# A change to a kernel

A Trainium2 kernel in raw Bass. Each change is traced through the code before it is run; then its result is given, and at the end why.

## The inputs

From the reference program:

~~~python
kernel_name = 'mk_vit_tower_d1_tok_img1024_r4_4b0058'
~~~

The reference program's inputs, by name, type and shape:

~~~text
x: float32 [16, 64, 256, 4]
L0_tok_Wq_w: float32 [64, 64]
L0_tok_Wq_b: float32 [64]
L0_tok_Wk_w: float32 [64, 64]
L0_tok_Wk_b: float32 [64]
L0_tok_Wv_w: float32 [64, 64]
L0_tok_Wv_b: float32 [64]
L0_tok_w_bias: float32 [256, 256]
L0_tok_out_w: float32 [256, 256]
L0_tok_out_b: float32 [256]
L0_tok_ln_g: float32 [256]
L0_tok_ln_b: float32 [256]
L0_tok_local_mask: bool [256, 256]
L0_attn_Wq: float32 [256, 256]
L0_attn_Wk: float32 [256, 256]
L0_attn_Wv: float32 [256, 256]
L0_attn_norm_w: float32 [8, 32]
L0_attn_Wo: float32 [256, 256]
L0_attn_bo: float32 [256]
L0_attn_diff_weight: float32 []
L0_ffn_clip_x: float32 [1]
L0_ffn_clip_down: float32 [1]
L0_ffn_w_gate: float32 [704, 256]
L0_ffn_w_up: float32 [704, 256]
L0_ffn_w_down: float32 [256, 704]
~~~

## The kernel

This version passes the check below. Parts that the changes do not touch are left out, as marked.

~~~python
from contextlib import ExitStack
import concourse.bass as bass
from concourse import mybir
ALU = mybir.AluOpType
ACT = mybir.ActivationFunctionType
AX = mybir.AxisListType
F32 = mybir.dt.float32
BF16 = mybir.dt.bfloat16
U8 = mybir.dt.uint8
I32 = mybir.dt.int32
P = 128
NB = 16
L = 256
# ... lines 14 to 24 left out
I = 704
NI = (I + P - 1) // P
HALVES = (0, NI // 2)
ROWS = [min(P, I - P * t) for t in range(NI)]
CH = 512
NC = NB * L // CH
TT = CH // P
# ... lines 32 to 60 left out
        before = self.past[-2] if len(self.past) > 1 else None
# ... lines 62 to 146 left out
def build(nc, xt, xn, wa, ba, ob, wbt, maskt, outw, lng, lnb, wq, wk, wv, wo, nw, bo, dwt,
          clipx, clipd, wg, wu, wd, out):
    scr = nc.dram_tensor("split_scratch", [2, 2, P, NPAIR, NG * L], BF16, kind="Internal").ap()
    with ExitStack() as keep:
# ... lines 151 to 179 left out
        S = {n: sem(n) for n in """max_rounded max_split row_copied k_exp q_exp ekv_ready numden_done y_ready out_done
            xnb_ready h0_ready ln_stats ln_padded ln_powered ln_rstd xhat_ready h1_scaled h1_ready ln2_stats ln2_padded ln2_powered ln2_rstd x1_ready
            h1_kept x1T_done x1T_copied qk_done qk_high qk_rest qk_middle qk_split scratch_written v_done
            v_copied ring_filled ring_drained scores_done exp_done av_done pair_ready sums_done osum_read combined oT_done squared
            meansq_read rms_ready wo_done h2_ready ln3_stats ln3_padded ln3_powered ln3_rstd x2_ready x2T_done x2T_copied
            amax_ready vector_chain""".split()}
        s_stack = [[sem(f"stacks_loaded_g{g}_{p}") for p in range(2)] for g in range(NG)]
        s_passed = sem("passed")
        F = {n: sem("ffn_" + n) for n in """constants inverse_ready top_ready top_turned top_found top_spread scale_ready
            x_magic x_floor xq_ready gate_done up_done silu_done ups_ready even_ready odd_ready hid_max chain
# ... lines 190 to 195 left out
        with ExitStack() as work:
# ... lines 197 to 282 left out
            tiles = [[(t, r) for t, r in enumerate(ROWS)], [(t, r) for t, r in enumerate(ROWS)],
                     [(t, P) for t in range(NK)]]
            turns = []
            for t in range(NI):
                for k in range(NK):
                    turns.append((2, quoted[2][:, k, t * P:t * P + ROWS[t]], P, ROWS[t],
                                  wdt[0:ROWS[t], t, k * P:(k + 1) * P]))
            for n, wt in ((0, wgt), (1, wut)):
                for t in range(NI):
                    for k in range(NK):
                        turns.append((n, quoted[n][0:ROWS[t], t, k * P:(k + 1) * P], ROWS[t], P,
                                      wt[:, k, t * P:t * P + ROWS[t]]))
            with nc.Block() as block:
                @block.sync
                def _(sp):
# ... lines 298 to 329 left out
                    for n, w in ((0, wg), (1, wu)):
                        sp.dma_start(raw[n][:, 0:NI - 1, :], rows(w[0:P * (NI - 1), :])).then_inc(s_wf[n], 16)
                        sp.dma_start(raw[n][0:ROWS[-1], NI - 1, :], w[P * (NI - 1):I, :]).then_inc(s_wf[n], 16)
# ... lines 333 to 403 left out
                def _(pe):
# ... lines 405 to 408 left out
                    def turn_weights(m):
                        pe.wait_ge(s_id, 6)
                        for n in range(m * NI * NK, (m + 1) * NI * NK):
                            _, src, rows, cols, dst = turns[n]
# ... lines 413 to 416 left out
                            nc.tensor.transpose(qt[n % 4][0:cols, 0:rows], src, identh[0:rows, 0:rows]).then_inc(s_wt, 1)
# ... lines 418 to 446 left out
                    def half(r):
                        return slice(r * FD, (r + 1) * FD)
                    def keys_values(ring, b):
# ... lines 450 to 455 left out
                        for h in range(NK):
                            for t in range(NT):
                                for r in range(2):
                                    c = (h * NT + t) * 2 * FD
                                    last = mm(rg[:, r, c:c + 2 * FD].rearrange("p (w c) -> p w c", w=2),
                                              xts[half(r), par, h, t * P:(t + 1) * P], wqkv[half(r), 0:2, half(r)])
                                    if h == NK - 1 and t == NT - 1:
                                        last.then_inc(S["ring_filled"], 1)
                    def queries(ring, b):
# ... lines 465 to 468 left out
                        for h in range(NK):
                            for r in range(2):
                                last = mm(rg[half(h), r, 0:L], wqkv[half(r), 2, half(r)], xts[half(r), par, h, :])
                                if h == NK - 1:
                                    last.then_inc(S["ring_filled"], 1)
                    def scores(b, u):
# ... lines 475 to 481 left out
                        for half in range(2):
                            if b[0] is not None or 16 * b[1] + 2 * u + half - 1 > 0:
                                pe.wait_ge(S["exp_done"], at(b, 16, 2 * u + half - 1))
                            for j in range(2):
                                m = slot(g, (2 * half + j) * 2 + i)
                                last = mm(ex[:, half, j * L:(j + 1) * L],
# ... lines 488 to 998 left out
                    pe.wait_ge(F["constants"], 2)
# ... lines 1000 to 1007 left out
                def _(act):
# ... lines 1009 to 1016 left out
                    def copies(m):
                        for n in range(m * NI * NK + 1, (m + 1) * NI * NK, 2):
                            _, _, rows, cols, dst = turns[n]
                            act.wait_ge(s_wt, n + 1)
                            nc.scalar.activation(dst, qt[n % 4][0:cols, 0:rows], ACT.Copy).then_inc(s_wc[1], 1)
# ... lines 1022 to 1027 left out
                    def exponentials(b, u):
                        for half in range(2):
                            act.wait_ge(S["scores_done"], at(b, 16, 2 * u + half + 1))
                            if half == 0 and (b[0] is not None or 8 * b[1] + u >= 4):
                                act.wait_ge(S["av_done"], at(b, 8, u - 3))
                                act.wait_ge(S["pair_ready"], at(b, 4, u // 2 - 1))
                            nc.scalar.activation(pr[:, u % 4, 2 * half:2 * half + 2, :], ex[:, half, :], ACT.Exp,
# ... lines 1035 to 1282 left out
                    act.wait_ge(F["constants"], 2)
                    nc.scalar.activation(first[:], magic[:], ACT.Silu)
                @block.vector
                def _(ve):
# ... lines 1287 to 1313 left out
                    def copy(n):
                        _, _, rows, cols, dst = turns[n]
                        ve.wait_ge(s_wt, n + 1)
                        nc.vector.tensor_copy(dst, qt[n % 4][0:cols, 0:rows]).then_inc(s_wc[0], 1)
# ... lines 1318 to 1659 left out
                    ve.wait_ge(S["x2T_copied"], CH // L)
                    nc.vector.tensor_scalar(x2t[:, :, 0:CH], x2t[:, :, 0:CH], inv[:, 0:1], MAGIC, ALU.mult, ALU.add
# ... lines 1662 to 1664 left out
                def _(pool):
# ... lines 1666 to 1676 left out
                    nc.gpsimd.memset(magic[:], MAGIC).then_inc(F["constants"], 1)
                    nc.gpsimd.memset(row[:], 1.0).then_inc(F["constants"], 1)
# ... lines 1679 to 1855 left out
                        pair_sum(B[13], 1)
                        scales_of(0, B[15], "ln")
                        split_max(ring, B[13], 1)
                        first_affine(B[15])
                        scales_of(1, B[15], "ln2")
                        scales_of(2, B[12], "ln3")
                        pair_sum(B[13], 2)
                        split_max(ring, B[14], 0)
                        low_part(B[15], 0)
                        low_part(B[15], 1)
                        pair_sum(B[13], 3)
                        split_max(ring, B[14], 1)
                        join(B[13], 0)
                        pair_sum(B[14], 0)
                        join(B[13], 1)
                        pair_sum(B[14], 1)
                        split_max(ring, B[15], 0)
                        pair_sum(B[14], 2)
                        join(B[14], 0)
                        root_mean_square(B[13])
                        pair_sum(B[14], 3)
                        split_max(ring, B[15], 1)
                        pair_sum(B[15], 0)
                        scales_of(2, B[13], "ln3")
                        join(B[14], 1)
                        pair_sum(B[15], 1)
                        pair_sum(B[15], 2)
                        pair_sum(B[15], 3)
                        keep(B[15])
                        join(B[15], 0)
                        join(B[15], 1)
                        root_mean_square(B[14])
                        root_mean_square(B[15])
                        scales_of(2, B[14], "ln3")
                        scales_of(2, B[15], "ln3")
                    schedule(pool, head, tick, tail)
        with ExitStack() as ffn:
            def sb(name, shape, dt=F32):
                return ffn.enter_context(nc.sbuf_tensor(name, shape, dt))
            hid = sb("hid", [P, NI, NB * L])
            xq = sb("xq", [P, NK, NB * L], BF16)
            sil = sb("sil", [P, 3, CH])
            ups = sb("ups", [P, NI // 2, CH])
            hmx = sb("hmx", [P, 2, NC])
            sda = sb("sda", [P, NK])
            x2flat = x2t[:].rearrange("p k l -> p (k l)")
            hq = x2flat[:, 0:NI * CH].bitcast(BF16).rearrange("p (s t l) -> p s t l", s=2, t=NI)
            ob = x2flat[:, NI * CH:NI * CH + 2 * TT * E].rearrange("p (s t e) -> p s t e", s=2, t=TT)
            dts = x2flat[:, NI * CH + 2 * TT * E:NI * CH + 2 * TT * E + 2 * NK * CH].rearrange(
                "p (s k l) -> p s k l", s=2, k=NK)
            banks = ffn.enter_context(nc.psum_tensor("banks", [P, 8, 512], F32))
            gup = banks[:, 0:6, :].rearrange("p (s n) l -> p s n l", n=2)
            turned, spread = banks[0:1, 6, 0:P], banks[:, 7, 0:1]
            dnt = [banks[:, 2 * par:2 * par + 2, :] for par in range(2)]
            dnp = [banks[:, 4 + 2 * par:6 + 2 * par, :] for par in range(2)]
            hrows = hall[:].rearrange("p b t e -> p (b t) e")
            orows = out.rearrange("(n p) e -> p n e", p=P)
            s_outp = [sem("out_written0"), sem("out_written1")]
            def ntile(c, t):
                return c * NI + t
            def of(c, t):
                if t < 0:
                    c, t = c - 1, t + NI
                return c * (NI // 2) + t // 2 + 1
            def made(eng, c, t):
                eng.wait_ge(F["odd_ready" if t % 2 else "even_ready"], of(c, t))
            def cols(c):
                return slice(c * CH, (c + 1) * CH)
            with nc.Block() as block:
                @block.gpsimd
                def _(pool):
                    nc.gpsimd.memset(hid[ROWS[-1]:P, NI - 1, cols(0)], 0.0).then_inc(F["constants"], 1)
                    def round_x(c):
                        v = x2t[:, :, cols(c)]
                        nc.gpsimd.tensor_scalar(v, v, inv[:, 0:1], MAGIC, ALU.mult, ALU.add).then_inc(F["x_magic"], 1)
                    pool.wait_ge(F["x_magic"], 2)
                    pool.wait_ge(F["constants"], 3)
                    for c in range(NC):
                        for t in range(1, NI, 2):
                            r = ROWS[t]
# ... lines 1936 to 1945 stand in the diff
                def _(act):
                    act.wait_ge(F["inverse_ready"], 1)
                    v = x2t[:, :, cols(1)]
                    nc.scalar.activation(v, v, ACT.Identity, bias=magic[:], scale=inv[:, 0:1]
                                         ).then_inc(F["x_magic"], 1)
                    act.wait_ge(F["scale_ready"], 1)
                    for c in range(NC):
                        for t in range(NI):
                            r = ROWS[t]
                            act.wait_ge(F["gate_done"], ntile(c, t) + 1)
                            if c > 0 or t >= 3:
                                made(act, c, t - 3)
                            nc.scalar.activation(sil[0:r, t % 3, :], gup[0:r, t % 3, 0, :], ACT.Silu,
                                                 scale=sga[0:r, 0, t:t + 1]).then_inc(F["silu_done"], 1)
                            if t % 2:
                                act.wait_ge(F["up_done"], ntile(c, t) + 1)
                                if c > 0:
                                    made(act, c - 1, t)
                                nc.scalar.activation(ups[0:r, t // 2, :], gup[0:r, t % 3, 1, :], ACT.Copy,
                                                     scale=sga[0:r, 1, t:t + 1]).then_inc(F["ups_ready"], 1)
                    def hid_magic(v, s):
                        nc.scalar.activation(v, v, ACT.Identity, bias=magic[:], scale=inv[:, 1:2]).then_inc(s, 1)
                    def scale_down(c):
                        act.wait_ge(F["down_done"], c + 1)
                        if c >= 2:
                            act.wait_ge(F["down_turned"], c - 1)
                        for k in range(NK):
                            last = nc.scalar.activation(dts[:, c % 2, k, :], dnt[c % 2][:, k, :], ACT.Copy,
                                                        scale=sda[:, k:k + 1])
                        last.then_inc(F["scaled"], 1)
                    act.wait_ge(F["inverse_ready"], 2)
                    for t in range(1, NI):
                        hid_magic(hid[:, t, cols(0)], F["tile_magic"])
                    for a in HALVES:
                        hid_magic(hid[:, a:a + NI // 2, cols(1)], F["tile_magic"])
                    hid_magic(hid[:, :, cols(2)], F["rest_magic"])
                    act.wait_ge(F["scale_ready"], 2)
                    for c in range(NC):
                        scale_down(c)
                        if c + 3 < NC:
                            hid_magic(hid[:, :, cols(c + 3)], F["rest_magic"])
                @block.vector
                def _(ve):
                    done = [1]
                    def link(ins):
                        done[0] += 1
                        ins.then_inc(F["chain"], 1)
                        ve.wait_ge(F["chain"], done[0])
                    def quantise(c):
                        ve.wait_ge(F["x_magic"], c + 1)
                        nc.vector.tensor_scalar(xq[:, :, cols(c)], x2t[:, :, cols(c)], MAGIC - QMAX - 1.0, MAGIC,
                                                ALU.max, ALU.subtract).then_inc(F["x_floor"], 1)
                        ve.wait_ge(F["x_floor"], c + 1)
                        nc.vector.tensor_scalar(xq[:, :, cols(c)], xq[:, :, cols(c)], QMAX, None, ALU.min
# ... lines 2000 to 2006 stand in the diff
                        nc.vector.tensor_reduce(hmx[:, half, c:c + 1], hid[:, t:t + NI // 2, cols(c)], AX.XY, ALU.max,
                                                apply_absolute_value=True).then_inc(F["hid_max"], 1)
                    quantise(0)
                    for c in range(NC):
                        for t in range(0, NI, 2):
                            r = ROWS[t]
                            ve.wait_ge(F["up_done"], ntile(c, t) + 1)
                            ve.wait_ge(F["silu_done"], ntile(c, t) + 1)
                            nc.vector.scalar_tensor_tensor(hid[0:r, t, cols(c)], gup[0:r, t % 3, 1, :],
                                                           sga[0:r, 1, t:t + 1], sil[0:r, t % 3, :],
                                                           ALU.mult, ALU.mult).then_inc(F["even_ready"], 1)
                            if t == 0 and c < NC - 1:
                                quantise(c + 1)
                            if t == 2 and c > 0:
                                largest(c - 1, 1)
                            if t == 4:
                                largest(c, 0)
                    largest(NC - 1, 1)
                    ve.wait_ge(F["hid_max"], 2 * NC)
                    nc.vector.tensor_reduce(top[:, 1:2], hmx[:], AX.XY, ALU.max).then_inc(F["top_ready"], 1)
                    ve.wait_ge(F["top_turned"], 2)
                    nc.vector.tensor_reduce(lead[:, 1:2], turned, AX.X, ALU.max).then_inc(F["top_found"], 1)
                    ve.wait_ge(F["top_spread"], 2)
                    link(nc.vector.tensor_scalar(scl[:, 1:2], spread, sig[:, 1:2], 1.0 / QMAX, ALU.mult, ALU.mult))
                    nc.vector.reciprocal(inv[:, 1:2], scl[:, 1:2]).then_inc(F["inverse_ready"], 1)
                    def clamped(v, h, n):
                        nc.vector.tensor_scalar(h, v, MAGIC - QMAX - 1.0, MAGIC, ALU.max, ALU.subtract
                                                ).then_inc(F["tile_floor"], 1)
                        ve.wait_ge(F["tile_floor"], n)
                        nc.vector.tensor_scalar(h, h, QMAX, None, ALU.min).then_inc(F["tile_ready"], 1)
                    def hid_tile(t):
                        v = hid[:, t, cols(0)]
                        if t == 0:
                            ve.wait_ge(F["inverse_ready"], 2)
                            link(nc.vector.tensor_scalar(v, v, inv[:, 1:2], MAGIC, ALU.mult, ALU.add))
                        else:
                            ve.wait_ge(F["tile_magic"], t)
                        clamped(v, hq[:, 0, t], t + 1)
                    def hid_half(n):
                        a = HALVES[n]
                        ve.wait_ge(F["tile_magic"], NI + n)
                        clamped(hid[:, a:a + NI // 2, cols(1)], hq[:, 1, a:a + NI // 2], NI + n + 1)
                    for t in range(NI):
                        hid_tile(t)
                    nc.vector.tensor_scalar(sda[:], swd[:], scl[:, 1:2], None, ALU.mult).then_inc(F["scale_ready"], 1)
                    def hid_quantise(c):
                        ve.wait_ge(F["down_done"], c - 1)
                        ve.wait_ge(F["rest_magic"], c - 1)
                        nc.vector.tensor_scalar(hq[:, c % 2], hid[:, :, cols(c)], MAGIC - QMAX - 1.0, MAGIC,
                                                ALU.max, ALU.subtract).then_inc(F["first_clamp"], 1)
                        ve.wait_ge(F["first_clamp"], c - 1)
                        nc.vector.tensor_scalar(hq[:, c % 2], hq[:, c % 2], QMAX, None, ALU.min).then_inc(F["hq_ready"], 1)
                    def finish(c):
                        ve.wait_ge(F["down_turned"], c + 1)
                        if c >= 2:
                            ve.wait_ge(s_outp[c % 2], c // 2 * 16)
                        nc.vector.tensor_tensor(ob[:, c % 2], dnp[c % 2].rearrange("p n (t e) -> p (n t) e", e=E),
                                                hrows[:, c * TT:(c + 1) * TT, :], ALU.add).then_inc(F["out_ready"], 1)
                    for n in range(len(HALVES)):
                        hid_half(n)
                    for c in range(NC):
                        if c + 2 < NC:
                            hid_quantise(c + 2)
                        finish(c)
                @block.tensor
                def _(pe):
                    for _ in range(4):
                        nc.tensor.matmul(gup[:, 0, 0, :], wgt[:, 0, 0:P], wgt[:, 0, 0:L * 2], start=True, stop=True)
                    for c in range(NC):
                        pe.wait_ge(F["xq_ready"], c + 1)
                        for t in range(NI):
                            r = ROWS[t]
                            for n, w, s in ((0, wgt, "gate_done"), (1, wut, "up_done")):
                                if c > 0 or t >= 3:
                                    if n == 0:
                                        pe.wait_ge(F["silu_done"], ntile(c, t) - 2)
                                    elif (t - 3) % 2:
                                        pe.wait_ge(F["ups_ready"], of(c, t - 3))
                                    else:
                                        made(pe, c, t - 3)
                                for k in range(NK):
                                    last_mm = nc.tensor.matmul(gup[0:r, t % 3, n, :], w[:, k, t * P:t * P + r],
                                                               xq[:, k, cols(c)], start=k == 0, stop=k == NK - 1)
                                last_mm.then_inc(F[s], 1)
                    def warm(n):
                        for _ in range(n):
                            nc.tensor.matmul(gup[:, 0, 0, :], wgt[:, 0, 0:P], xq[:, 0, cols(0)], start=True, stop=True)
                    pe.wait_ge(F["ups_ready"], of(NC - 1, 3))
                    pe.wait_ge(F["silu_done"], ntile(NC - 1, 3) + 1)
# ... lines 2096 to 2102 left out
                    def down_tiles(c):
                        for t in range(NI):
                            r = ROWS[t]
# ... lines 2106 to 2113 left out
                    def down(c):
                        pe.wait_ge(F["hq_ready"], c - 1)
                        pe.wait_ge(F["scaled"], c - 1)
                        for k in range(NK):
                            for t in range(NI):
                                r = ROWS[t]
# ... lines 2120 to 2135 left out
                    for c in range(2, NC):
                        down(c)
                        turn_down(c - 1)
                    turn_down(NC - 1)
                @block.sync
                def _(sp):
                    for c in range(NC):
                        sp.wait_ge(F["out_ready"], c + 1)
                        sp.dma_start(orows[:, c * TT:(c + 1) * TT, :], ob[:, c % 2]).then_inc(s_outp[c % 2], 16)
                    for par in range(2):
                        sp.wait_ge(s_outp[par], NC // 2 * 16)
# ... lines 2147 to 2180 left out
~~~

## The check

Each version is built for the chip and then run in the instruction-level simulator with its race detector on. The run must end, and the outputs must be finite and agree with the reference within bounds. A version can fail by a data race, a semaphore race, a deadlock, NaN or inf, wrong values, a read of memory that it has not written, or a refusal by the build. The simulator fills memory that was never written with NaN and refuses most reads of bytes that still belong to an earlier tile.

## Change 1, to the kernel above

~~~diff
--- before.py
+++ after.py
@@ -1936,10 +1936,10 @@
                             pool.wait_ge(F["ups_ready"], of(c, t))
                             nc.gpsimd.tensor_tensor(hid[0:r, t, cols(c)], ups[0:r, t // 2, :],
                                                     sil[0:r, t % 3, :], ALU.mult).then_inc(F["odd_ready"], 1)
-                            if c == 0 and t == 1:
-                                pool.wait_ge(F["odd_ready"], 1)
-                                nc.gpsimd.memset(hid[ROWS[-1]:P, NI - 1, CH:], 0.0).then_inc(F["constants"], 1)
-                                pool.wait_ge(F["constants"], 4)
+                            if c < NC - 1 and t == 3:
+                                made(pool, c, 3)
+                                nc.gpsimd.memset(hid[ROWS[-1]:P, NI - 1, cols(c + 1)], 0.0).then_inc(F["constants"], 1)
+                                pool.wait_ge(F["constants"], 4 + c)
                             if c < NC - 2 and t == 1:
                                 round_x(c + 2)
                 @block.scalar
@@ -2000,7 +2000,7 @@
                                                 ).then_inc(F["xq_ready"], 1)
                     def largest(c, half):
                         t = half * NI // 2
-                        if c < 2:
+                        if half:
                             ve.wait_ge(F["constants"], 3 + c)
                         made(ve, c, t + NI // 2 - 2)
                         made(ve, c, t + NI // 2 - 1)
~~~

### Trace

1. Hunks in order.
   - Hunk 1 (pool, `F["odd_ready"]`, `F["constants"]`, `hid`): the single memset of `hid[64:128, 5, CH:]` after c=0, t=1, with its waits (odd_ready 1, constants 4), goes. A memset of one 512-column chunk, `cols(c + 1)`, after t=3 of c=0..6 comes in, with `made(pool, c, 3)` before it and a wait for `constants` 4+c after it.
   - Hunk 2 (vector, `largest`): the wait for `constants` 3+c, formerly made in both halves for c<2, is now made for half 1 in every c.

2. Sizes. I=704 gives NI=6 and ROWS=[128,128,128,128,128,64]. CH=512 and NC=4096/512=8. The pad is partitions 64..127 of tile 5.

3. Is every pad column still written? `cols(0)` is set before the loop. c=0 writes columns 512..1023, c=3 writes `cols(4)`, and c=6 writes `cols(7)`, 3584..4095. The condition `c < NC - 1` stops at 6. Chunks 0..7 are all covered, each once.

4. Can `made(pool, c, 3)` hang? It waits for odd_ready at `of(c, 3)` = 3c+1+1 = 3c+2. Pool has issued t=1,3,5 of each earlier c (3c increments) and then t=1 and t=3, so 3c+2. For c=0 that is 2, for c=3 it is 11, for c=6 it is 20. All these producers stand ahead of the wait on the same queue, and they need only `ups_ready` and silu, which do not depend on the new memset. The count is met.

5. Does the `constants` count match? Magic, row and the first pad memset make 3, and `pool.wait_ge(F["constants"], 3)` precedes the loop. c=0 raises it to 4 and waits 4+0=4. c=3 raises it to 7 and waits 7. c=6 raises it to 10 and waits 10. Every new increment follows a completed wait on the one before, so a value names one set of increments. The earlier consumers printed wait for 2 and remain satisfied.

6. Does vector wait for the right memset? `largest(c, 1)` reads `hid[:, 3:6, cols(c)]`. Chunk c is cleared in trip c-1, giving 3+c. c=0 waits 3 (first memset), c=1 waits 4, c=4 waits 7, and c=7 waits 10. The call for c stands at c+1, t==2, or after the loop for c=7. Pool reaches trip c-1, t=3 without needing `largest(c, 1)`, since that trip depends on matmuls and activations of chunk c-1. No cycle arises.

7. Does half 0 lose an ordering? Its t is 0, so it reads tiles 0..2 only, and the pad lies in tile 5. `made(ve, c, 1)` and `made(ve, c, 2)` cover the odd tile 1 and the even tiles 0 and 2. The dropped wait protected nothing that this reduction touches. In half 1, t=3, and the waits on tiles 4 and 5 bring odd_ready to 3c+3, covering tile 3 also.

8. Can a memset collide with something in flight? Pool's own tile-5 product writes partitions 0..63. Vector's `largest(c-1, 1)` or `largest(c, 0)` reads other columns or other tiles. The even writes touch tiles 0, 2 and 4. ScalarE's `hid_magic` rewrites all 128 partitions of `hid`, but waits for `inverse_ready` 2, which vector gives after `largest(7, 1)` has seen constants 10. All seven pad clears, as well as the first, are therefore ordered before that rewrite.

9. Removed waits and neighbours. In c=0, `round_x(2)` now follows the t=1 product with no memset or wait between. It changes `x2t[:, :, cols(2)]` using `inv`, neither written by the product; the start wait on `x_magic` 2 remains ahead. The Trainium skill ("GPSIMD Engine Reference") says consecutive Pool instructions are no barrier between Q7 cores when one reads partitions that another core wrote. Here neither instruction reads what the other wrote, so nothing stale can be read. The new memset likewise reads nothing.

10. Legality. The memset is float32 in SBUF, 64 partitions from partition 64, 512 elements, zero. It touches no PSUM and stays inside the tensor's 4096 columns. No allocation grows.

11. Weighing. No fault was found in coverage, counts or ordering. The riskiest new access is the clear of `cols(7)` at c=6, read by `largest(7, 1)`; `ve.wait_ge(F["constants"], 3 + c)` with value 10 closes it. The forecast is that the version passes.

Verdict before the run: it passes the check (chance of passing: 95 in 100).

### Result

The version passed the check. It also gave the right result on a Trainium2 chip.

## Why change 1 passed

A near version failed with a data race:

~~~text
RaceCondition: Serialization hazard (Pool instruction with Q7 core 4 writing SBUF partitions 64-79 then Pool instruction with Q7 core 0 writing SBUF partitions 64-79): the earlier instruction is Pool instruction #513 and engine Pool is only synchronized with Pool instructions through #510 when the current instruction issues; two Q7 cores both reading, or both writing, the same 16 SBUF partitions at the same time can corrupt data and hang the Pool engine (seen on trn2 hardware). Make the Pool engine wait for the earlier instruction's completion before it issues the current one.
Earlier instruction:
[cut]
~~~

From that version to this one:

~~~diff
--- before.py
+++ after.py
@@ -1938,5 +1938,7 @@
                                                     sil[0:r, t % 3, :], ALU.mult).then_inc(F["odd_ready"], 1)
                             if c < NC - 1 and t == 3:
+                                made(pool, c, 3)
                                 nc.gpsimd.memset(hid[ROWS[-1]:P, NI - 1, cols(c + 1)], 0.0).then_inc(F["constants"], 1)
+                                pool.wait_ge(F["constants"], 4 + c)
                             if c < NC - 2 and t == 1:
                                 round_x(c + 2)
~~~

The delicate place is the engine Pool itself. The `t == 3` product writes all 128 partitions from partition 0, so its Q7 core 4 handles 64-79. The memset writes `hid[ROWS[-1]:P, ...]` from partition 64, so its core 0 handles the same 64-79. Their columns differ, but the message's rule concerns cores on the same 16 partitions, not bytes: "make the Pool engine wait for the earlier instruction's completion". The skill page warns only about reads of what another core wrote; the write-write rule comes from the message.

`made(pool, c, 3)` waits for `odd_ready` 3c+2, which is that product's completion. The near version lacks it and also lacks the wait on `constants`. Its message has core 4 writing first and core 0 second, with Pool instruction #513 not yet waited for (synchronized only through #510). Likely #513 is the `t == 3` product and the current instruction the memset.

The second added line, `pool.wait_ge(F["constants"], 4 + c)`, covers the reverse order. Before the next full-width product (`t == 1` of the next chunk, core 4 on 64-79), the memset is complete. The `t == 5` product between them covers only partitions 0-63. A version with only one of the two lines was not run.

The trace in hindsight. The forecast was right, but its reasons did not reach the main risk. Steps 3, 5 and 6 correctly settled pad coverage, the `constants` counts and the wait before `largest`. Step 4 tested `made(pool, c, 3)` only for a hang, and step 8, on collisions, left out the full-width `t == 3` product. Step 9 stopped at stale reads, and step 11 named the clear of `cols(7)`, read by `largest(7, 1)`, as the riskiest access; the near run points to the Pool pair instead. The result settles that the two waits order the Q7 cores and cause no deadlock.

To carry over. When a Pool instruction starting at a nonzero partition is placed among Pool instructions starting at partition 0, map each one's Q7 cores from its start partition and check for a completion wait on both sides wherever different cores share 16 partitions, even if the columns are disjoint.
